# Macaron layer: mixture-of-experts FFN, Mamba selective scan, then FFN again

A Trainium2 kernel in raw Bass, and a series of changes to it. Each change is traced through the code, then its result is given.

The kernel runs a pipeline of units: unit `k` applies the first FFN pass to chunk `k` and the second pass to chunk `k - LAG`, while the Mamba stages work on chunks `k - 1`, `k - 2` and `k - 3`. Each of the five engines has its own hand-ordered instruction list, built from unrolled units and a hardware loop. The PE makes projections, expert products, transposes and spreads in PSUM; the scalar engine does activations and decays; the vector engine does normalisation, routing, gating and scans; the pool adds experts and states. Many SBUF buffers carry two roles, such as `acc` as `sp_abs`, `xn` as `sp_exp` and `xm` as `dt_low`. Work across and within engines is ordered by semaphore counts, which outside the set-up grow by a fixed number per unit or chunk.

## The inputs

The reference program's inputs, by name, type and shape:

~~~text
L0_attn_hidden_states: float32 [2, 1024, 128]
L0_attn_in_proj_w: float32 [128, 512]
L0_attn_conv_w: float32 [256, 4]
L0_attn_conv_b: float32 [256]
L0_attn_x_proj_w: float32 [256, 96]
L0_attn_dt_proj_w: float32 [64, 256]
L0_attn_dt_bias: float32 [256]
L0_attn_A_log: float32 [256, 16]
L0_attn_D_param: float32 [256]
L0_attn_out_proj_w: float32 [256, 128]
L0_ffn_Wg: float32 [128, 8]
L0_ffn_bg: float32 [8]
L0_ffn_W1: float32 [8, 128, 512]
L0_ffn_b1: float32 [8, 512]
L0_ffn_W2: float32 [8, 512, 128]
L0_ffn_b2: float32 [8, 128]
L0_ffn_gamma: float32 [128]
L0_ffn_beta: float32 [128]
~~~

## The kernel

This version passes the check below. Parts that the changes do not touch are left out, as marked.

~~~python
from contextlib import ExitStack
import concourse.bass as bass
from concourse import mybir
F32 = mybir.dt.float32
F32R = mybir.dt.float32r
ALU = mybir.AluOpType
ACT = mybir.ActivationFunctionType
AX = mybir.AxisListType.X
P = 128
CT = 256
TT = CT // P
LAG = 4
EPS_LN = 1e-5
EPS_GATE = 1e-8
FAR = -3.0e38
NSLOT = 8
WB = 3
SPREAD = 2
BB = 3
HALF_LN2 = 0.34657359027997264
LEAD = 0.28174657258139
A1, A0 = 1.267423698171514, 1.1272198435930603
B1, B0 = -0.7712079220645582, 2.0020421682902847
def wait(eng, sem, value):
    if isinstance(value, int) and value <= 0:
        return
    eng.wait_ge(sem, value)
def macaron(nc, hidden, in_w, conv_w, conv_b, xp_w, dt_w, dt_b, a_log, d_par, out_w,
            Wg, bg, W1, b1, W2, b2, gamma, beta, cw_dram, out):
    NB, L, D = hidden.shape
    E, _, DFF = W1.shape
    M = DFF // P
    DI = in_w.shape[1] // 2
    H = DI // P
    NS = a_log.shape[1]
    KC = conv_w.shape[1]
    R = dt_w.shape[0]
    CHUNKS = NB * L // CT
    NT = CHUNKS * TT
    UNITS = CHUNKS + LAG
    LOOP = (LAG + 1, CHUNKS - 1)
    WORK = E * M + E
    ADDS = E - 1
    NB1 = E * M
    ROWS = NB1 + 3 * H
    with ExitStack() as ctx:
        def sb(name, shape, dt=F32):
            return ctx.enter_context(nc.sbuf_tensor(name, shape, dt))
        def sem(name):
            return ctx.enter_context(nc.semaphore(name))
        def flat(ap):
            return ap.rearrange("p a b -> p (a b)")
# ... lines 53 to 55 left out
        wg_hi = sb("wg_hi", [P, E], F32R)
        wg_lo = sb("wg_lo", [P, E], F32R)
        win_hi = sb("win_hi", [P, 2 * DI], F32R)
        win_lo = sb("win_lo", [P, 2 * DI], F32R)
        xp_sb = sb("xp_sb", [P, H, R + 2 * NS])
        dtw_sb = sb("dtw_sb", [R, DI])
        wout_sb = sb("wout_sb", [P, H, D])
        b2_sb = sb("b2_sb", [E, D])
        gamma_h = sb("gamma_h", [P, D])
        beta_h = sb("beta_h", [P, D])
        bg_sb = sb("bg_sb", [P, E])
        cols = sb("cols", [P, ROWS])
        convw_sb = sb("convw_sb", [P, H, KC])
        a_neg = sb("a_neg", [P, H, NS])
        ident = sb("ident", [P, P])
        pick = sb("pick", [2 * 2 * NS, 2 * NS], F32R)
        mhalf = sb("mhalf", [P, 2 * TT])
        rank = sb("rank", [P, 2 * TT, E])
        b1_col = cols[:, 0:NB1]
        convb_col = cols[:, NB1:NB1 + H]
        dtb_col = cols[:, NB1 + H:NB1 + 2 * H]
        dpar_col = cols[:, NB1 + 2 * H:ROWS]
        xs = sb("xs", [P, NT, D])
        hid = sb("hid", [P, E * M, 2 * CT])
        STAGED = E * M - E - 3
        w1_in = [hid[:, E * M - 1 - e, :] for e in range(E)]
        wg_in, win_in = hid[:, STAGED + 2, 0:E], hid[:, STAGED + 1, 0:2 * DI]
        rows = hid[0:ROWS, STAGED, 0:P]
        cwB = sb("cwB", [P, E, 2 * CT])
        cwT = sb("cwT", [E, 2 * CT])
        xn = sb("xn", [P, 2 * TT, D])
        x_hi = sb("x_hi", [P, 2 * CT], F32R)
        x_lo = sb("x_lo", [P, 2 * CT], F32R)
        gated = sb("gated", [P, 2, 2 * CT])
        acc = sb("acc", [P, 2 * CT])
        on = xn
        f_st = sb("f_st", [P, 2 * TT, 6])
        f_mv = sb("f_mv", [P, 2 * TT, 2])
        f_ve = sb("f_ve", [P, 2 * TT])
        f_rs = sb("f_rs", [P, 2 * TT])
        o_st = sb("o_st", [P, 2 * TT, 6])
        o_mv = sb("o_mv", [P, 2 * TT, 2])
        o_ve = sb("o_ve", [P, 2 * TT])
        o_rs = sb("o_rs", [P, 2 * TT])
        lg = sb("lg", [P, 2 * TT, E])
        lg2 = sb("lg2", [P, 2 * TT, E])
        sh = sb("sh", [P, 2 * TT, E])
        ex = sb("ex", [P, 2 * TT, E])
        num = lg2
        cw = sb("cw", [P, 2 * TT, E])
        eq = sb("eq", [P, 2 * TT, E])
        first = sb("first", [P, 2 * TT, E])
        both = sb("both", [P, 2 * TT, E])
        top = sb("top", [P, 2 * TT])
        best = sb("best", [P, 2 * TT])
        whole = sb("whole", [P, 2 * TT])
        den = sb("den", [P, 2 * TT])
        spare = sb("spare", [P, 1])
        sp_bias = sb("sp_bias", [P, 3])
        xm = sb("xm", [P, TT, D])
        xm_hi = sb("xm_hi", [P, CT], F32R)
        xm_lo = sb("xm_lo", [P, CT], F32R)
        m_st = sb("m_st", [P, TT, 6])
        m_mv = sb("m_mv", [P, TT, 2])
        m_ve = sb("m_ve", [P, TT])
        m_rs = sb("m_rs", [P, TT])
        xpad = sb("xpad", [P, H, KC - 1 + CT])
        halo = sb("halo", [P, 2, H, KC - 1])
        u = sb("u", [P, H, CT])
        zs_next = sb("zs_next", [P, H, CT])
        z_tanh, x_tanh = gated[:, 0], gated[:, 1]
        zs = sb("zs", [P, H, CT])
        dt_low = flat(xm[:, :, :])[0:R]
        bc = sb("bc", [4 * NS, CT], F32R)
        dt = sb("dt", [P, H, CT])
        dtu = sb("dtu", [P, H, CT])
        decay = sb("decay", [P, NSLOT, H, CT])
        drive = sb("drive", [P, 2, H, CT])
        state = sb("state", [P, 2, H, CT])
        seen = sb("seen", [P, 2, H, CT])
        y_acc = sb("y_acc", [P, H, CT])
        carry = sb("carry", [P, 2, H, NS])
        carry_new = sb("carry_new", [P, H, NS])
        sp_abs = acc[:, :].rearrange("p (h t) -> p h t", h=H)
        sp_exp = xn[:, :, :].rearrange("p (h r) d -> p h (r d)", h=H)
        sp_pos, sp_tanh, sp_b = dt[:, :, :], sp_abs, sp_abs
        sp_s4, sp_sq = sp_exp, xpad[:, :, KC - 1:]
        sp_a = sp_sq
        work = [ctx.enter_context(nc.psum_tensor(f"work{i}", [P, 512], F32)) for i in range(WB)]
        f_bank = ctx.enter_context(nc.psum_tensor("f_bank", [P, 512], F32))
        m_bank = ctx.enter_context(nc.psum_tensor("m_bank", [P, 512], F32))
        bc_bank = [ctx.enter_context(nc.psum_tensor(f"bc_bank{i}", [P, 512], F32)) for i in range(BB)]
        ld_x0 = sem("ld_x0")
        ld_x = sem("ld_x")
        ld_w1 = [sem(f"ld_w1_{e}") for e in range(E)]
        ld_w2 = sem("ld_w2")
        ld_vec = sem("ld_vec")
        ld_mamba = sem("ld_mamba")
        consts_made = sem("consts_made")
        ident_made = sem("ident_made")
        pool_setup = sem("pool_setup")
        split_made = sem("split_made")
        cols_turned = sem("cols_turned")
        cols_made = sem("cols_made")
        a_made = sem("a_made")
        scaled = sem("scaled")
        ln_f = sem("ln_f")
        rstd_f = sem("rstd_f")
        x_turned = sem("x_turned")
        x_split = sem("x_split")
        logits_made = sem("logits_made")
        route = sem("route")
        tanhs = sem("tanhs")
        cw_turned = sem("cw_turned")
        cwT_made = sem("cwT_made")
        cw_stored = sem("cw_stored")
        cw_spread = [sem(f"cw_spread_{i}") for i in range(E // SPREAD)]
        work_full = sem("work_full")
        gelu_done = sem("gelu_done")
        gate_done = sem("gate_done")
        acc_added = sem("acc_added")
        out_turned = sem("out_turned")
        ln_o = sem("ln_o")
        rstd_o = sem("rstd_o")
        affine = sem("affine")
        ffn1_added = sem("ffn1_added")
        ffn2_added = sem("ffn2_added")
        stored = sem("stored")
        ln_m = sem("ln_m")
        rstd_m = sem("rstd_m")
        xm_turned = sem("xm_turned")
        xm_split = sem("xm_split")
        inx_made = sem("inx_made")
        inz_made = sem("inz_made")
        xpad_made = sem("xpad_made")
        halo_set = sem("halo_set")
        z_read = sem("z_read")
        conv = sem("conv")
        x_tanhed = sem("x_tanhed")
        silu = sem("silu")
        xdbl_made = sem("xdbl_made")
        xdbl_read = sem("xdbl_read")
        dt_made = sem("dt_made")
        dt_read = sem("dt_read")
        sp_act = sem("sp_act")
        sp_dve = sem("sp_dve")
        begun = sem("begun")
        bc_spread = sem("bc_spread")
        decay_made = sem("decay_made")
        drive_made = sem("drive_made")
        scanned = sem("scanned")
        seen_made = sem("seen_made")
        y_added = sem("y_added")
        carry_kept = sem("carry_kept")
        carry_moved = sem("carry_moved")
        y_gated = sem("y_gated")
        mamba_made = sem("mamba_made")
        mamba_added = sem("mamba_added")
        N_OF = {0: [], 1: [0], 2: [1], 3: [2], 4: [3, 4], 5: [5], 6: [6], 7: [7]}
        N_A = 8
        N_BEGIN, N_HIGH, N_X, N_XIN = 4, 10, 13, 14
        ROUTE = 23
        ROUTES = {0: range(10), 1: range(10, 16), 2: range(16, ROUTE)}
        ROUTES.update({e: () for e in range(3, E)})
        SPD = 6
        SPA = 5
        def parts(k):
            if not isinstance(k, int):
                return True, True
            return 0 <= k < CHUNKS, LAG <= k < UNITS
        def span(k):
            f1, f2 = parts(k)
            return (0 if f1 else TT), (2 * TT if f2 else TT)
        def chunk_ok(c):
            return not isinstance(c, int) or 0 <= c < CHUNKS
        def unit_ok(k):
            return not isinstance(k, int) or 0 <= k < UNITS
        def x_tile(k, j):
            at = TT * k + j if j < TT else TT * (k - LAG) + j - TT
            return xs[:, at, :] if isinstance(at, int) else xs[:, bass.ds(at, 1), :].rearrange("p a d -> p (a d)")
        def x_chunk(c):
            at = TT * c
            return xs[:, at:at + TT, :] if isinstance(at, int) else xs[:, bass.ds(at, TT), :]
        def over_units(eng, body):
            for k in range(LOOP[0]):
                body(k)
            with eng.Fori(*LOOP) as k:
                body(k)
            for k in range(LOOP[1], UNITS + 1):
                body(k)
        def bc_wide(n, half):
            return bc_bank[n % BB][:, half * CT:(half + 1) * CT].rearrange(
                "p (a t) -> p a t", a=1).to_broadcast([P, H, CT])
        block = ctx.enter_context(nc.Block())
        @block.sync
        def _(sp):
            def load_x(b, r, q0):
                dst = xs[:, :, :].rearrange("p (q b r) d -> p q b r d", b=NB, r=TT)[:, q0:, b, r]
                src = hidden[b].rearrange("(q r p) d -> p q r d", p=P, r=TT)[:, q0:, r]
                sp.dma_start(dst, src).then_inc(ld_x, 16)
            sp.dma_start(xs[:, 0:TT, :], hidden[0, 0:CT].rearrange("(r p) d -> p r d", p=P)).then_inc(ld_x0, 16)
            sp.dma_start(rows[0:NB1, :], b1.rearrange("e (m p) -> (e m) p", p=P)).then_inc(ld_vec, 16)
            for i, v in enumerate((conv_b, dt_b, d_par)):
                sp.dma_start(rows[NB1 + H * i:NB1 + H * i + H, :],
# ... lines 260 to 307 left out
        def _(pool):
# ... lines 309 to 319 left out
            def rstd_unit(k, ve, rs, needed, done):
                t0, t1 = span(k)
                pool.wait_ge(needed, 4 * k + 3)
                g.tensor_tensor(rs[:, t0:t1], ve[:, t0:t1], mhalf[:, t0:t1], ALU.pow).then_inc(done, 1)
# ... lines 324 to 355 left out
            def k_is0(k):
                return isinstance(k, int) and k == 0
            def body(k):
                c1, c2, c3 = k - 1, k - 2, k - 3
                for e in range(E):
                    if chunk_ok(c3) and e < E - 1:
                        add_state(c3, N_A + e - 1)
                    if e == 1 and unit_ok(k - 1):
                        rstd_unit(k - 1, o_ve, o_rs, ln_o, rstd_o)
                    if e == 3 and unit_ok(k - 1):
                        out_affine(k - 1)
                for e in range(E):
                    if e == 0 and chunk_ok(c1):
                        pool.wait_ge(ln_m, 4 * c1 + 3)
                        g.tensor_tensor(m_rs[:, :], m_ve[:, :], mhalf[:, 0:TT], ALU.pow).then_inc(rstd_m, 1)
                    if e == 0 and chunk_ok(c3):
                        add_state(c3, NS - 2)
                        add_state(c3, NS - 1)
                    if e >= 1 and unit_ok(k):
                        add_expert(k, e)
                    if chunk_ok(c2):
                        for n in N_OF[e]:
                            if n >= 1:
                                add_state(c2, n - 1)
                    if e == 3 and unit_ok(k + 1):
                        rstd_unit(k + 1, f_ve, f_rs, ln_f, rstd_f)
# ... lines 382 to 384 left out
        def _(dve):
# ... lines 386 to 390 left out
            def split(hi, lo, src):
                v.tensor_copy(hi, src).then_inc(split_made, 1)
                n_split[0] += 1
                dve.wait_ge(split_made, n_split[0])
                v.tensor_tensor(lo, src, hi.bitcast(F32), ALU.subtract).then_inc(split_made, 1)
                n_split[0] += 1
            def carry_wait():
                v.memset(spare[:, :], 0.0)
# ... lines 399 to 413 left out
            def ln_apply(src, dst, tiles, mv, rs, done):
                for j in tiles:
                    last = v.tensor_scalar(dst[:, j, :], src(j), mv[:, j, 0:1], rs[:, j:j + 1],
                                           ALU.subtract, ALU.mult)
                last.then_inc(done, 1)
# ... lines 419 to 428 left out
            def pre_apply(k):
                tiles = range(*span(k))
                dve.wait_ge(rstd_f, k + 1)
                wait(dve, x_turned, k)
                ln_apply(lambda j: x_tile(k, j), xn, tiles, f_mv, f_rs, ln_f)
            def pre_split(k):
# ... lines 435 to 441 left out
                v.tensor_tensor(x_lo[:, c0:c1], f_bank[:, c0:c1], x_hi[:, c0:c1].bitcast(F32),
                                ALU.subtract).then_inc(x_split, 1)
            def router(k, i):
                t0, t1 = span(k)
                nt = t1 - t0
                cut = slice(t0, t1)
                def wide(t):
                    return t[:, cut].rearrange("p (a b) -> p a b", b=1).to_broadcast([P, nt, E])
                if i == 0:
# ... lines 451 to 455 left out
                    return
                dve.wait_ge(route, ROUTE * k + i)
                if i == 1:
                    made = v.tensor_reduce(top[:, cut], lg[:, cut], AX, ALU.max)
# ... lines 460 to 512 left out
            def gate(k, e):
                t0, t1 = span(k)
                c0, c1 = t0 * P, t1 * P
                dve.wait_ge(work_full, WORK * k + E * M + e + 1)
                if e % SPREAD == 0:
                    dve.wait_ge(cw_spread[e // SPREAD], 16 * k + 16)
                wait(dve, acc_added, ADDS * k + (max(1, e - 2) if e >= 2 else 0))
                v.tensor_tensor(gated[:, e % 2, c0:c1], work[e % WB][:, c0:c1], cwB[:, e, c0:c1],
                                ALU.mult).then_inc(gate_done, 1)
            def out_norm(k):
                tiles = range(*span(k))
                dve.wait_ge(out_turned, k + 1)
                ln_stats(lambda j: f_bank[:, j * D:(j + 1) * D], tiles, o_st, ln_o, 4 * k)
                ln_moments(tiles, o_st, o_mv, o_ve, ln_o, 4 * k)
            def out_apply(k):
                tiles = range(*span(k))
                dve.wait_ge(rstd_o, k + 1)
                ln_apply(lambda j: f_bank[:, j * D:(j + 1) * D], on, tiles, o_mv, o_rs, ln_o)
            def out_add(k):
                f1, f2 = parts(k)
                dve.wait_ge(affine, 2 * k + 2)
                if f1:
                    v.tensor_tensor(x_chunk(k), x_chunk(k), on[:, 0:TT], ALU.add).then_inc(ffn1_added, 1)
                if f2:
                    v.tensor_tensor(x_chunk(k - LAG), x_chunk(k - LAG), on[:, TT:2 * TT], ALU.add).then_inc(ffn2_added, 1)
            def m_tile(c):
                return lambda j: x_tile(c, j)
            def m_norm(c):
                dve.wait_ge(ffn1_added, c + 1)
                ln_stats(m_tile(c), range(TT), m_st, ln_m, 4 * c)
                ln_moments(range(TT), m_st, m_mv, m_ve, ln_m, 4 * c)
            def m_apply(c):
                dve.wait_ge(rstd_m, c + 1)
                wait(dve, dt_made, c)
                ln_apply(m_tile(c), xm, range(TT), m_mv, m_rs, ln_m)
            def m_split(c):
                dve.wait_ge(xm_turned, c + 1)
                wait(dve, inz_made, c)
                dve.wait_ge(xm_split, 2 * c + 1)
                v.tensor_tensor(xm_lo[:, :], m_bank[:, 0:CT], xm_hi[:, :].bitcast(F32), ALU.subtract).then_inc(xm_split, 1)
            def m_halo(c):
# ... lines 554 to 558 left out
                v.tensor_copy(halo[:, 1], xpad[:, :, CT:CT + KC - 1]).then_inc(halo_set, 1)
            def m_carry(c):
                dve.wait_ge(carry_kept, NS * c + NS)
                v.tensor_copy(carry[:, 0], carry[:, 1]).then_inc(carry_moved, 1)
                dve.wait_ge(carry_moved, 2 * c + 1)
                v.tensor_copy(carry[:, 1], carry_new[:, :, :]).then_inc(carry_moved, 1)
            def m_conv(c, routes=()):
                for t in range(KC - 1):
                    for step in routes[2 * t:2 * t + 1]:
                        router(*step)
                    dve.wait_ge(conv, KC * c + t + 1)
                    for h in range(H):
                        last = v.scalar_tensor_tensor(u[:, h], xpad[:, h, t:t + CT], convw_sb[:, h, t:t + 1],
                                                      u[:, h], ALU.mult, ALU.add)
                        if h == 0:
                            for step in routes[2 * t + 1:2 * t + 2]:
                                router(*step)
                    last.then_inc(conv, 1)
            def m_silu(c, of_z):
# ... lines 578 to 583 left out
            def m_xdbl(c):
                dve.wait_ge(xdbl_read, 3 * c + 2)
                v.tensor_tensor(bc[2 * NS:4 * NS, :], m_bank[R:R + 2 * NS, 0:CT],
                                bc[0:2 * NS, :].bitcast(F32), ALU.subtract).then_inc(xdbl_read, 1)
            def m_s4(c):
                dve.wait_ge(sp_act, SPA * c + 2)
                v.scalar_tensor_tensor(sp_s4, sp_tanh, 1.0, sp_exp, ALU.add, ALU.mult).then_inc(sp_dve, 1)
            def m_softplus(c):
                base = [SPD * c + 1]
                def step(ins):
                    ins.then_inc(sp_dve, 1)
                    base[0] = base[0] + 1
                    dve.wait_ge(sp_dve, base[0])
                dve.wait_ge(sp_act, SPA * c + 4)
                step(v.tensor_scalar(sp_b, sp_b, LEAD / 4, B0 * LEAD / 4, ALU.mult, ALU.add))
                dve.wait_ge(sp_act, SPA * c + 5)
                step(v.scalar_tensor_tensor(sp_b, sp_a, A0, sp_b, ALU.add, ALU.mult))
                step(v.tensor_tensor(sp_b, sp_b, sp_s4, ALU.mult))
                dve.wait_ge(dt_read, 2 * c + 2)
                step(v.tensor_tensor(dt[:, :, :], sp_b, sp_pos, ALU.add))
                v.tensor_tensor(flat(dtu[:, :, :]), flat(dt[:, :, :]), flat(u[:, :, :]), ALU.mult).then_inc(sp_dve, 1)
            def m_state(c, n, routes=()):
                if n < NS:
                    dve.wait_ge(bc_spread, NS * c + n + 1)
                    if n == 0:
                        dve.wait_ge(sp_dve, SPD * c + SPD)
                    if n >= 2:
                        dve.wait_ge(scanned, NS * c + n - 1)
                    v.tensor_tensor(drive[:, n % 2], dtu[:, :, :], bc_wide(n, 0), ALU.mult).then_inc(drive_made, 1)
                for step in routes[0:1]:
                    router(*step)
                if n >= 1:
                    dve.wait_ge(scanned, NS * c + n)
                    wait(dve, y_added, NS * c + n - 2)
                    v.tensor_tensor(seen[:, (n - 1) % 2], state[:, (n - 1) % 2], bc_wide(n - 1, 1),
                                    ALU.mult).then_inc(seen_made, 1)
                for step in routes[1:2]:
                    router(*step)
                if n < NS:
                    dve.wait_ge(drive_made, NS * c + n + 1)
                    dve.wait_ge(decay_made, NS * c + n + 1)
                    wait(dve, carry_kept, NS * c + n - 1)
                    if n >= 2:
                        dve.wait_ge(seen_made, NS * c + n - 1)
                    if n == 0:
                        wait(dve, carry_moved, 2 * c)
                    for h in range(H):
                        last = v.tensor_tensor_scan(state[:, n % 2, h], decay[:, n % NSLOT, h], drive[:, n % 2, h],
                                                    carry[:, 0, h, n:n + 1], ALU.mult, ALU.add)
                        if h == 0:
                            for step in routes[2:3]:
                                router(*step)
                    last.then_inc(scanned, 1)
                for step in routes[3:]:
                    router(*step)
            def m_gate(c):
                dve.wait_ge(y_added, NS * c + NS)
                dve.wait_ge(begun, 2 * c + 2)
                v.tensor_tensor(flat(y_acc[:, :, :]), flat(y_acc[:, :, :]), flat(zs[:, :, :]), ALU.mult).then_inc(y_gated, 1)
            def m_add(c):
                dve.wait_ge(mamba_made, c + 1)
                v.tensor_tensor(x_chunk(c), x_chunk(c), m_bank[:, 0:TT * D].rearrange("p (a d) -> p a d", d=D),
                                ALU.add).then_inc(mamba_added, 1)
            dve.wait_ge(ld_vec, 16 * 6)
            split(wg_hi[:, :], wg_lo[:, :], wg_in)
            pre_norm(0)
            dve.wait_ge(consts_made, 1)
            dve.wait_ge(pool_setup, 2)
            pre_apply(0)
            dve.wait_ge(cols_turned, 1)
            v.tensor_copy(cols[:, :], m_bank[:, 0:ROWS]).then_inc(cols_made, 1)
            for e in range(E):
                if e == 1:
                    pre_split(0)
                if e == 3:
                    for i in range(14):
                        router(0, i)
                dve.wait_ge(ld_w1[e], 16)
                split(w1_hi[:, e], w1_lo[:, e], w1_in[e])
            for i in range(14, ROUTE):
                router(0, i)
            dve.wait_ge(ld_mamba, 16 * 8)
            split(win_hi[:, :], win_lo[:, :], win_in)
            dve.wait_ge(cols_made, 1)
            v.tensor_scalar(convb_col, convb_col, 0.5, None, ALU.mult)
            v.tensor_scalar(flat(convw_sb[:, :, :]), flat(convw_sb[:, :, :]), 0.5, None, ALU.mult)
            v.tensor_scalar(gamma_h[:, :], gamma_h[:, :], 0.5, None, ALU.mult).then_inc(scaled, 1)
            v.tensor_scalar(beta_h[:, :], beta_h[:, :], 0.5, None, ALU.mult).then_inc(scaled, 1)
            dve.wait_ge(ident_made, 1)
            v.tensor_copy(pick[0:2 * NS, :], ident[0:2 * NS, 0:2 * NS])
            v.tensor_copy(pick[2 * NS:4 * NS, :], ident[2 * NS:4 * NS, 2 * NS:4 * NS]).then_inc(cols_made, 1)
            def body(k):
                c1, c2, c3 = k - 1, k - 2, k - 3
                for e in range(E):
                    routes = [(k, i) for i in ROUTES[e]] if unit_ok(k) and not (isinstance(k, int) and k == 0) else []
                    state_routes, other_routes = routes[:4], routes[4:]
                    if e == 5 and unit_ok(k):
                        cw_copy(k)
                    if chunk_ok(c2):
                        if e == 4:
                            m_silu(c2, False)
                        if e == 7:
                            m_xdbl(c2)
                    if chunk_ok(c3) and e < E - 1:
                        m_state(c3, N_A + e, state_routes)
                    else:
                        for step in state_routes:
                            router(*step)
                    if e == 0 and chunk_ok(c2):
                        m_halo(c2)
                        m_conv(c2, other_routes)
                    else:
                        if e == 2 and chunk_ok(c2):
                            m_silu(c2, True)
                        for step in other_routes:
                            router(*step)
                    if e == 1 and unit_ok(k - 1):
                        out_norm(k - 1)
                    if e == 2 and unit_ok(k - 1):
                        out_apply(k - 1)
                    if e == 4 and unit_ok(k - 1):
                        out_add(k - 1)
                if chunk_ok(c1):
                    m_norm(c1)
                if chunk_ok(c3):
                    m_state(c3, NS - 1)
                if chunk_ok(c2):
                    m_s4(c2)
                if chunk_ok(c3):
                    m_state(c3, NS)
                for e in range(E):
                    if unit_ok(k):
                        gate(k, e)
                    if e == 0 and chunk_ok(c2):
                        m_softplus(c2)
                    if e == 1:
                        if chunk_ok(c3):
                            m_gate(c3)
                            m_carry(c3)
                    if e == 3 and chunk_ok(c3):
                        m_add(c3)
                    if e == 4 and chunk_ok(c1):
                        m_split(c1)
                    if unit_ok(k + 1):
                        if e == 3:
                            pre_norm(k + 1)
                        if e == 4:
                            pre_apply(k + 1)
                        if e == 6:
                            pre_split(k + 1)
                    if chunk_ok(c2):
                        for n in N_OF[e]:
                            m_state(c2, n)
                    if e == 1 and chunk_ok(c1):
                        m_apply(c1)
            over_units(dve, body)
        @block.scalar
        def _(act):
            s = nc.scalar
            act.dma_start(gamma_h[:, :], gamma.rearrange("(a e) -> a e", a=1).to_broadcast([P, D])).then_inc(ld_mamba, 16)
            act.dma_start(beta_h[:, :], beta.rearrange("(a e) -> a e", a=1).to_broadcast([P, D])).then_inc(ld_mamba, 16)
            act.dma_start(a_neg[:, :, :], a_log.rearrange("(h p) n -> p h n", p=P)).then_inc(ld_mamba, 16)
            act.dma_start(convw_sb[:, :, :], conv_w.rearrange("(h p) n -> p h n", p=P)).then_inc(ld_mamba, 16)
            act.dma_start(b2_sb[:, :], b2).then_inc(ld_w2, 16)
            act.wait_ge(cols_made, 1)
            def gelu(k, e, m):
                t0, t1 = span(k)
                c0, c1 = t0 * P, t1 * P
                i = e * M + m
                act.wait_ge(work_full, WORK * k + i + 1)
                if isinstance(k, int) and k == 0 and i == STAGED:
                    act.wait_ge(split_made, 2 * (E + 2))
                s.activation(hid[:, i, c0:c1], work[i % WB][:, c0:c1], ACT.Gelu,
                             bias=b1_col[:, i:i + 1]).then_inc(gelu_done, 1)
            def softmax_tanh(k):
                t0, t1 = span(k)
                act.wait_ge(route, ROUTE * k + 3)
                s.activation(ex[:, t0:t1], sh[:, t0:t1], ACT.Tanh, scale=0.5).then_inc(tanhs, 1)
            def m_xin(c):
                act.wait_ge(inx_made, c + 1)
                wait(act, conv, KC * c)
                wait(act, halo_set, 3 * c)
                wait(act, sp_dve, SPD * c)
                s.activation(xpad[:, :, KC - 1:], m_bank[:, :].rearrange("p (h t) -> p h t", h=H),
                             ACT.Copy).then_inc(xpad_made, 1)
                for h in range(H):
                    last = s.activation(u[:, h], m_bank[:, h * CT:(h + 1) * CT], ACT.Identity,
                                        scale=convw_sb[:, h, KC - 1:KC], bias=convb_col[:, h:h + 1])
                last.then_inc(conv, 1)
            def m_zin(c):
                act.wait_ge(inz_made, c + 1)
                wait(act, begun, 2 * c)
                s.activation(flat(zs_next[:, :, :]), m_bank[:, :], ACT.Copy, scale=0.5).then_inc(z_read, 1)
                wait(act, acc_added, ADDS * (c + 2))
                s.activation(z_tanh, m_bank[:, :], ACT.Tanh, scale=0.5).then_inc(z_read, 1)
            def m_xtanh(c):
                act.wait_ge(conv, KC * c + KC)
                s.activation(x_tanh, flat(u[:, :, :]), ACT.Tanh).then_inc(x_tanhed, 1)
            def m_xdbl(c):
                act.wait_ge(xdbl_made, c + 1)
                s.activation(dt_low, m_bank[0:R, 0:CT], ACT.Copy).then_inc(xdbl_read, 1)
                wait(act, bc_spread, NS * c)
                s.activation(bc[0:2 * NS, :], m_bank[R:R + 2 * NS, 0:CT], ACT.Copy).then_inc(xdbl_read, 1)
            def m_pre(c):
                act.wait_ge(dt_made, c + 1)
                if isinstance(c, int) and c == 0:
                    act.wait_ge(pool_setup, 2)
                act.wait_ge(out_turned, c + 2)
                for h in range(H):
                    src = m_bank[:, h * CT:(h + 1) * CT]
                    last = s.activation(sp_abs[:, h], src, ACT.Abs, bias=dtb_col[:, h:h + 1])
                last.then_inc(dt_read, 1)
            def m_softplus(c):
                act.wait_ge(dt_read, 2 * c + 1)
                f1, f2 = parts(c + 1)
                if f2:
                    act.wait_ge(ffn2_added, c + 2 - LAG)
                else:
                    act.wait_ge(ffn1_added, c + 2)
                s.activation(sp_exp, sp_abs, ACT.Exp, scale=-1.0).then_inc(sp_act, 1)
                s.activation(sp_tanh, sp_abs, ACT.Tanh, scale=0.5, bias=sp_bias[:, 0:1]).then_inc(sp_act, 1)
            def m_squares(c):
                act.wait_ge(sp_dve, SPD * c + 1)
                s.activation(sp_sq, sp_s4, ACT.Square, scale=0.25).then_inc(sp_act, 1)
                act.wait_ge(sp_act, SPA * c + 3)
                s.activation(sp_b, sp_sq, ACT.Square, bias=sp_bias[:, 2:3]).then_inc(sp_act, 1)
                s.activation(sp_a, sp_sq, ACT.Square, bias=sp_bias[:, 1:2]).then_inc(sp_act, 1)
                for h in range(H):
                    src = m_bank[:, h * CT:(h + 1) * CT]
                    last = s.activation(sp_pos[:, h], src, ACT.Relu, bias=dtb_col[:, h:h + 1])
                last.then_inc(dt_read, 1)
            def m_begin(c):
                wait(act, mamba_made, c)
                for h in range(H):
                    last = s.activation(y_acc[:, h], u[:, h], ACT.Copy, scale=dpar_col[:, h:h + 1])
                last.then_inc(begun, 1)
                s.activation(flat(zs[:, :, :]), flat(zs_next[:, :, :]), ACT.Copy).then_inc(begun, 1)
            def x_high(k):
                t0, t1 = span(k)
                c0, c1 = t0 * P, t1 * P
                act.wait_ge(x_turned, k + 1)
                wait(act, work_full, WORK * (k - 1) + E * M)
                s.activation(x_hi[:, c0:c1], f_bank[:, c0:c1], ACT.Copy).then_inc(x_split, 1)
            def m_high(c):
                act.wait_ge(xm_turned, c + 1)
                wait(act, inz_made, c)
                s.activation(xm_hi[:, :], m_bank[:, 0:CT], ACT.Copy).then_inc(xm_split, 1)
            def decays(c, n):
                if isinstance(c, int) and c == 0 and n == 0:
                    act.wait_ge(a_made, 2)
                if n == 0:
                    act.wait_ge(sp_dve, SPD * c + SPD - 1)
                wait(act, scanned, NS * c + n - NSLOT + 1)
                for h in range(H):
                    last = s.activation(decay[:, n % NSLOT, h], dt[:, h], ACT.Exp, scale=a_neg[:, h, n:n + 1])
                last.then_inc(decay_made, 1)
            def body(k):
                c1, c2, c3 = k - 1, k - 2, k - 3
                for e in range(E):
                    for m in range(M):
                        if unit_ok(k):
                            gelu(k, e, m)
                        if e == E - 1 and m == 0 and chunk_ok(c2):
                            m_xdbl(c2)
                    if e == 0 and unit_ok(k):
                        softmax_tanh(k)
                    if chunk_ok(c2):
                        if e == 1:
                            m_zin(c2)
                        if e == 3:
                            m_xtanh(c2)
                if isinstance(k, int) and k == 0:
                    act.wait_ge(ld_mamba, 16 * 8)
                    s.activation(flat(a_neg[:, :, :]), flat(a_neg[:, :, :]), ACT.Exp).then_inc(a_made, 1)
                    act.wait_ge(a_made, 1)
                    s.activation(flat(a_neg[:, :, :]), flat(a_neg[:, :, :]), ACT.Copy, scale=-1.0).then_inc(a_made, 1)
                if chunk_ok(c3):
                    decays(c3, NS - 1)
                if chunk_ok(c2):
                    m_pre(c2)
                    m_softplus(c2)
                    m_squares(c2)
                    for n in range(N_BEGIN):
                        decays(c2, n)
                    m_begin(c2)
                    for n in range(N_BEGIN, N_HIGH):
                        decays(c2, n)
                if chunk_ok(c1):
                    m_high(c1)
                if chunk_ok(c2):
                    for n in range(N_HIGH, N_X):
                        decays(c2, n)
                if unit_ok(k + 1):
                    x_high(k + 1)
                if chunk_ok(c2):
                    for n in range(N_X, N_XIN):
                        decays(c2, n)
                if chunk_ok(c1):
                    m_xin(c1)
                if chunk_ok(c2):
                    for n in range(N_XIN, NS - 1):
                        decays(c2, n)
            over_units(act, body)
        @block.tensor
        def _(pe):
            t = nc.tensor
            def three(dst, hi_w, lo_w, hi_x, lo_x):
                t.matmul(dst, hi_w, hi_x, start=True, stop=False)
                t.matmul(dst, hi_w, lo_x, start=False, stop=False)
                return t.matmul(dst, lo_w, hi_x, start=False, stop=True)
            def last_use(uses, i):
                return max(j for j in range(uses) if j % WB == i)
            def turn_x(k):
                pe.wait_ge(ln_f, 4 * k + 4)
                wait(pe, cwT_made, k)
                for j in range(*span(k)):
                    last = t.transpose(f_bank[:, j * P:(j + 1) * P], xn[:, j, :], ident[:, :])
                last.then_inc(x_turned, 1)
            def logits(k):
                pe.wait_ge(x_split, 2 * k + 2)
                for j in range(*span(k)):
                    xh, xl = x_hi[:, j * P:(j + 1) * P], x_lo[:, j * P:(j + 1) * P]
                    dst = f_bank[:, j * E:(j + 1) * E]
                    t.matmul(dst, xh, wg_hi[:, :], start=True, stop=False)
                    t.matmul(dst, xh, wg_lo[:, :], start=False, stop=False)
                    last = t.matmul(dst, xl, wg_hi[:, :], start=False, stop=True)
                last.then_inc(logits_made, 1)
            def turn_cw(k):
                pe.wait_ge(route, ROUTE * k + ROUTE)
                wait(pe, ln_o, 4 * k)
                for j in range(*span(k)):
                    last = t.transpose(f_bank[0:E, j * P:(j + 1) * P], cw[:, j, :], ident[:, :])
                last.then_inc(cw_turned, 1)
# ... lines 917 to 942 left out
            def turn_out(k):
                pe.wait_ge(acc_added, ADDS * k + ADDS)
                if unit_ok(k + 1):
                    pe.wait_ge(route, ROUTE * (k + 1) + 1)
                for j in range(*span(k)):
                    dst = f_bank[:, j * D:(j + 1) * D]
# ... lines 949 to 951 left out
            def turn_xm(c):
                pe.wait_ge(ln_m, 4 * c + 4)
                wait(pe, mamba_added, c - 1)
                for j in range(TT):
                    last = t.transpose(m_bank[:, j * P:(j + 1) * P], xm[:, j, :], ident[:, :])
                last.then_inc(xm_turned, 1)
# ... lines 958 to 1000 left out
            def body(k):
                c1, c2, c3 = k - 1, k - 2, k - 3
                for e in range(E):
                    if e == 5 and unit_ok(k):
                        turn_cw(k)
                    if e == 0 and chunk_ok(c3):
                        spread(c3, N_A)
                    for m in range(M):
                        if unit_ok(k):
                            w1(k, e, m)
                        if m == 0 and e >= 1 and chunk_ok(c3):
                            spread(c3, N_A + e)
                    if e == 1 and unit_ok(k - 1):
                        turn_out(k - 1)
                    if not chunk_ok(c2):
                        continue
                    if e == 0:
                        in_proj(c2, 1, inz_made)
                    if e == 5:
                        x_proj(c2)
                    if e == 7:
                        dt_proj(c2)
                for e in range(E):
                    if unit_ok(k):
                        w2_(k, e)
                    if e == 2 and chunk_ok(c3):
                        out_proj(c3)
                    if chunk_ok(c2):
                        if e == 1:
                            pe.wait_ge(cols_made, 2)
                        for n in N_OF[e]:
                            spread(c2, n)
                    if chunk_ok(c1):
                        if e == 4:
                            turn_xm(c1)
                        if e == 6:
                            in_proj(c1, 0, inx_made)
                    if e == 5 and unit_ok(k + 1):
                        turn_x(k + 1)
                    if e == 7 and unit_ok(k + 1):
                        logits(k + 1)
            over_units(pe, body)
_INS = ["L0_attn_hidden_states", "L0_attn_in_proj_w", "L0_attn_conv_w", "L0_attn_conv_b", "L0_attn_x_proj_w",
        "L0_attn_dt_proj_w", "L0_attn_dt_bias", "L0_attn_A_log", "L0_attn_D_param", "L0_attn_out_proj_w",
        "L0_ffn_Wg", "L0_ffn_bg", "L0_ffn_W1", "L0_ffn_b1", "L0_ffn_W2", "L0_ffn_b2", "L0_ffn_gamma", "L0_ffn_beta"]
def kernel(**inputs):
# ... lines 1047 to 1051 left out
    for name in _INS:
        a = np.ascontiguousarray(inputs[name])
        arrays[f"in_{name}"] = a
        args.append(nc.dram_tensor(f"in_{name}", a.shape, mybir.dt.from_np(a.dtype), kind="ExternalInput").ap())
    experts = arrays["in_L0_ffn_W1"].shape[0]
    args.append(nc.dram_tensor("gate_scratch", (experts, 2 * CT), F32, kind="Internal").ap())
    shape = arrays["in_L0_attn_hidden_states"].shape
    args.append(nc.dram_tensor("out", shape, F32, kind="ExternalOutput").ap())
# ... lines 1060 to 1062 left out
~~~

## The check

Each version is built for the chip and then run in the instruction-level simulator with its race detector on. The run must end, and the outputs must be finite and agree with the reference within bounds. A version can fail by a data race (a PSUM bank conflict among them), a semaphore race, a deadlock, NaN or inf, wrong values, a read of memory that it has not written, or a refusal by the build. The simulator fills memory that was never written with NaN and refuses most reads of bytes that still belong to an earlier tile.

## Change 1, to the kernel above

~~~diff
--- before.py
+++ after.py
@@ -857,6 +857,8 @@
                     s.activation(flat(a_neg[:, :, :]), flat(a_neg[:, :, :]), ACT.Exp).then_inc(a_made, 1)
                     act.wait_ge(a_made, 1)
                     s.activation(flat(a_neg[:, :, :]), flat(a_neg[:, :, :]), ACT.Copy, scale=-1.0).then_inc(a_made, 1)
+                if chunk_ok(c2):
+                    m_softplus(c2)
                 if chunk_ok(c3):
                     decays(c3, NS - 1)
                 if chunk_ok(c2):
~~~

The change adds a call of `m_softplus(c2)` on the scalar engine ahead of `decays(c3, NS - 1)`, keeping the existing call after `m_pre(c2)`. Two things are to be checked: whether the `dt_read` value that the added call waits for can be reached before `m_pre(c2)` is issued, and whether the `sp_act` increments per chunk match the `SPA * c` offsets in its waits.

`dt_read` rises twice per chunk, once on the last `Abs` of `m_pre` and once on the last `Relu` of `m_squares`, both scalar-engine functions. The first chunk arrives at `k == 2`, with `c2` 0 and `c3` -1, so `decays(c3, NS - 1)` is skipped. After the expert loop the scalar queue now holds `m_softplus(0)`, then `m_pre(0)`. The former opens with `act.wait_ge(dt_read, 2 * c + 1)`, a wait for 1 while the count is 0. The increment that would give 1 stands behind this wait on the same queue.

The circle spreads from there. The vector engine stops in `m_s4(0)` at `dve.wait_ge(sp_act, SPA * c + 2)`, for increments that the parked `m_softplus(0)` would make, and no `gate(2, e)` behind it is issued.

`sp_act` is a second fault: two calls of two plus three in `m_squares` make 7 per chunk against `SPA = 5`, so chunk 1's waits would pass early. Chunk 0 never gets that far; the machine stands still.

Verdict: it deadlocks.

Result: the version deadlocked.

~~~text
DeadlockException: Deadlock detected!
simulate(): machine quiescent with 41 timeline(s) still parked — deadlock:
  core 0 I-107: parked on SemWait { wait: SyncWait { sync_type: semaphore, id: 129, ant_name: Some("cwT_made"), wait_mode: sem_ge_imm, wait_value: Some(4), wait_reg: None }, receive_overhead_ns: 0 }
  core 0 I-1516: parked on SemWait { wait: SyncWait { sync_type: semaphore, id: 162, ant_name: Some("sp_act"), wait_mode: sem_ge_imm, wait_value: Some(2), wait_reg: None }, receive_overhead_ns: 7 }
  core 0 I-1519: parked on DeviceAcquire { device: Engine { engine: DVE, component: WAIT_STAGE }, role: OTHER, parts: DeviceParts { mask: 65535, mode: 0 } }
[cut]
~~~

## Change 2, to the kernel above

This one passes the check and is taken as given; a later change starts from it.

~~~diff
--- before.py
+++ after.py
@@ -211,12 +211,12 @@
         y_gated = sem("y_gated")
         mamba_made = sem("mamba_made")
         mamba_added = sem("mamba_added")
-        N_OF = {0: [], 1: [0], 2: [1], 3: [2], 4: [3, 4], 5: [5], 6: [6], 7: [7]}
+        N_OF = {0: [], 1: [], 2: [0], 3: [1], 4: [2, 3], 5: [4], 6: [5, 6], 7: [7]}
         N_A = 8
-        N_BEGIN, N_HIGH, N_X, N_XIN = 4, 10, 13, 14
+        N_HIGH, N_X, N_XIN = 10, 13, 14
         ROUTE = 23
-        ROUTES = {0: range(10), 1: range(10, 16), 2: range(16, ROUTE)}
-        ROUTES.update({e: () for e in range(3, E)})
+        ROUTES = {0: range(10), 1: range(10, 14), 2: range(14, 19), 3: range(19, ROUTE)}
+        ROUTES.update({e: () for e in range(4, E)})
         SPD = 6
         SPA = 5
         def parts(k):
@@ -660,8 +660,6 @@
                         router(0, i)
                 dve.wait_ge(ld_w1[e], 16)
                 split(w1_hi[:, e], w1_lo[:, e], w1_in[e])
-            for i in range(14, ROUTE):
-                router(0, i)
             dve.wait_ge(ld_mamba, 16 * 8)
             split(win_hi[:, :], win_lo[:, :], win_in)
             dve.wait_ge(cols_made, 1)
@@ -672,6 +670,8 @@
             dve.wait_ge(ident_made, 1)
             v.tensor_copy(pick[0:2 * NS, :], ident[0:2 * NS, 0:2 * NS])
             v.tensor_copy(pick[2 * NS:4 * NS, :], ident[2 * NS:4 * NS, 2 * NS:4 * NS]).then_inc(cols_made, 1)
+            for i in range(14, ROUTE):
+                router(0, i)
             def body(k):
                 c1, c2, c3 = k - 1, k - 2, k - 3
                 for e in range(E):
@@ -703,25 +703,27 @@
                         out_apply(k - 1)
                     if e == 4 and unit_ok(k - 1):
                         out_add(k - 1)
-                if chunk_ok(c1):
-                    m_norm(c1)
-                if chunk_ok(c3):
-                    m_state(c3, NS - 1)
-                if chunk_ok(c2):
-                    m_s4(c2)
-                if chunk_ok(c3):
-                    m_state(c3, NS)
                 for e in range(E):
+                    if e == 2 and chunk_ok(c3):
+                        m_gate(c3)
                     if unit_ok(k):
                         gate(k, e)
+                    if e == 0 and chunk_ok(c1):
+                        m_norm(c1)
+                    if e == 0 and chunk_ok(c3):
+                        m_state(c3, NS - 1)
                     if e == 0 and chunk_ok(c2):
+                        m_s4(c2)
+                    if e == 0 and chunk_ok(c3):
+                        m_state(c3, NS)
+                    if e == 1 and chunk_ok(c2):
                         m_softplus(c2)
-                    if e == 1:
-                        if chunk_ok(c3):
-                            m_gate(c3)
-                            m_carry(c3)
+                    if e == 2 and chunk_ok(c3):
+                        m_carry(c3)
                     if e == 3 and chunk_ok(c3):
                         m_add(c3)
+                    if e == 1 and chunk_ok(c1):
+                        m_apply(c1)
                     if e == 4 and chunk_ok(c1):
                         m_split(c1)
                     if unit_ok(k + 1):
@@ -734,8 +736,6 @@
                     if chunk_ok(c2):
                         for n in N_OF[e]:
                             m_state(c2, n)
-                    if e == 1 and chunk_ok(c1):
-                        m_apply(c1)
             over_units(dve, body)
         @block.scalar
         def _(act):
@@ -843,7 +843,7 @@
                     for m in range(M):
                         if unit_ok(k):
                             gelu(k, e, m)
-                        if e == E - 1 and m == 0 and chunk_ok(c2):
+                        if e == E - 1 and m == 1 and chunk_ok(c2):
                             m_xdbl(c2)
                     if e == 0 and unit_ok(k):
                         softmax_tanh(k)
@@ -852,21 +852,23 @@
                             m_zin(c2)
                         if e == 3:
                             m_xtanh(c2)
+                        if e == 7:
+                            m_pre(c2)
                 if isinstance(k, int) and k == 0:
                     act.wait_ge(ld_mamba, 16 * 8)
                     s.activation(flat(a_neg[:, :, :]), flat(a_neg[:, :, :]), ACT.Exp).then_inc(a_made, 1)
                     act.wait_ge(a_made, 1)
                     s.activation(flat(a_neg[:, :, :]), flat(a_neg[:, :, :]), ACT.Copy, scale=-1.0).then_inc(a_made, 1)
+                if chunk_ok(c2):
+                    m_softplus(c2)
                 if chunk_ok(c3):
                     decays(c3, NS - 1)
                 if chunk_ok(c2):
-                    m_pre(c2)
-                    m_softplus(c2)
                     m_squares(c2)
-                    for n in range(N_BEGIN):
+                    for n in range(2):
                         decays(c2, n)
                     m_begin(c2)
-                    for n in range(N_BEGIN, N_HIGH):
+                    for n in range(2, N_HIGH):
                         decays(c2, n)
                 if chunk_ok(c1):
                     m_high(c1)
~~~

## Change 3, to the kernel above

~~~diff
--- before.py
+++ after.py
@@ -843,7 +843,7 @@
                     for m in range(M):
                         if unit_ok(k):
                             gelu(k, e, m)
-                        if e == E - 1 and m == 0 and chunk_ok(c2):
+                        if e == E - 1 and m == 1 and chunk_ok(c2):
                             m_xdbl(c2)
                     if e == 0 and unit_ok(k):
                         softmax_tanh(k)
~~~

The change moves the scalar engine's `m_xdbl(c2)` from after the last expert's first `gelu` to after its second. Two things are to be checked: whether the `gelu` at `m == 1` can finish without needing `xdbl_read` from the delayed call, and whether `m_bank` keeps the `x_proj` result until the delayed copies into `dt_low` and `bc` have read it.

For the last expert the PE issues `w1(k, e, 0)`, `spread(c3, N_A + e)`, the other `w1` calls, and only then `dt_proj(c2)`. The `gelu` at `m == 1` waits for `work_full`, served by the second `w1`. The spread between them is the last of chunk `c3`, which the call's own `wait(act, bc_spread, NS * c)` requires in either position. The vector engine's `m_xdbl(c2)`, at its last expert step, holds back only what that engine issues after it, such as `m_norm(c1)`, the last state steps of `c3` and the gates; the reads that free the spread's bank, `bc_bank[15 % 3]`, come earlier, in `m_state(c3, 12)` and `m_state(c3, 13)`. So that `gelu` completes with both copies outstanding.

`x_proj(c2)` fills `m_bank` at `e == 5`; the next listed stage of that chunk is `dt_proj(c2)`. An expert's `w1_in` is `2 * CT` = 512 columns, so M is 4. The last `w1`, index 31, uses `work[31 % 3]`, last read by `gelu` 28, which precedes the call in both positions. The queue position therefore never shielded `m_bank`; in the passing kernel `dt_proj`, whose body is left out, must wait on the `xdbl_read` counts. There is still one call per chunk with two increments, the vector engine still waits for `3 * c + 2` and adds the third, so every count keeps its meaning.

Verdict: it passes the check.

Result: the version passed the check.

## Change 4, on top of change 2

~~~diff
--- before.py
+++ after.py
@@ -843,7 +843,7 @@
                     for m in range(M):
                         if unit_ok(k):
                             gelu(k, e, m)
-                        if e == E - 1 and m == 1 and chunk_ok(c2):
+                        if e == E - 1 and m == 0 and chunk_ok(c2):
                             m_xdbl(c2)
                     if e == 0 and unit_ok(k):
                         softmax_tanh(k)
~~~

The change moves the scalar engine's `m_xdbl(c2)` from after the last expert's second `gelu` to after its first. Two things are to be checked: whether the `bc_spread` value `NS * c` can be reached before the remaining `gelu` calls are issued, and whether `xm` is free of earlier readers when the copy into `dt_low` overwrites it.

The second copy in `m_xdbl(c2)` stands behind `wait(act, bc_spread, NS * c)`. A chunk's 16 spreads are issued as `c2` for n = 0 to 7 through `N_OF`, and one unit later as `c3` for n = 8 to 15 through `N_A + e`, so the wait asks for `spread(c3, 15)`. The PE issues that right after `w1(k, 7, 0)`, ahead of `w1(k, 7, 1)`. Its bank, `bc_bank[15 % 3]`, was last read for n = 12 by the `seen` product of `m_state(c3, 13)`, which the vector engine issues at `e == 5`, before its own `xdbl_read` wait at `e == 7`. The value is reachable with the remaining `gelu` calls unissued.

`dt_low` is the first R rows of `xm`. `turn_xm(c2)` read `xm` one unit earlier, and the scalar queue waited for it in `m_high` with `act.wait_ge(xm_turned, c + 1)`. Use of the previous chunk's `dt_low` ended before that chunk's `m_pre` passed `act.wait_ge(dt_made, c + 1)`. The next writer, `m_apply(c1)`, waits for `dt_made` to reach `c1`, which is `c2 + 1`. No pending read is overwritten.

Verdict: it passes the check.

Result: the version passed the check.
